# A change to a kernel

A Trainium2 kernel in raw Bass. Each change is traced through the code before it is run; then its result is given, and at the end why.

## The inputs

From the reference program:

~~~python
kernel_name = 'mk_sandwich_d2_jaxref_r8_2c8213'
~~~

The reference program's inputs, by name, type and shape:

~~~text
L0_attn_x: float32 [1, 1024, 256]
L0_attn_w_qkv: float32 [6144, 256]
L0_attn_w_out: float32 [256, 2048]
L0_ffn_W_up: float32 [1024, 256]
L0_ffn_W_gate: float32 [1024, 256]
L0_ffn_W_down: float32 [256, 1024]
L1_attn_Wdq: float32 [64, 256]
L1_attn_Wuq: float32 [256, 64]
L1_attn_Wdkv: float32 [64, 256]
L1_attn_Wuk: float32 [256, 64]
L1_attn_Wuv: float32 [256, 64]
L1_attn_Wo: float32 [256, 256]
L1_ffn_lut: float32 [16]
L1_ffn_gate_idx: int32 [688, 256]
L1_ffn_up_idx: int32 [688, 256]
L1_ffn_down_idx: int32 [256, 688]
~~~

## The kernel

This version passes the check below. Parts that the changes do not touch are left out, as marked.

~~~python
from contextlib import ExitStack
import concourse.bass as bass
from concourse import mybir
F32 = mybir.dt.float32
F32R = mybir.dt.float32r
I32 = mybir.dt.int32
BF16 = mybir.dt.bfloat16
ALU = mybir.AluOpType
ACT = mybir.ActivationFunctionType
AX = mybir.AxisListType
P = 128
NT = 8
D = 256
H0 = 16
NE = 1024
NI = 688
NIP = 768
LN_EPS = 1e-5
Q_EPS = 1e-8
SCALE0 = 128.0 ** -0.5
NEG = -(2.0 ** 100)
class Lane:
    def __init__(self, sem):
        self.sem, self.n, self.items, self.seen = sem, 0, [], {}
    def wait(self, *toks):
        for tok in toks:
            if tok is not None and self.seen.get(tok[0].name, 0) < tok[1]:
                self.seen[tok[0].name] = tok[1]
                self.items.append(lambda e, tok=tok: e.wait_ge(tok[0], tok[1]))
    def do(self, fn, *toks):
        self.wait(*toks)
        self.items.append(fn)
    def op(self, fn, *toks):
        self.wait(*toks)
        self.n += 1
        self.items.append(lambda e: fn(e).then_inc(self.sem, 1))
        return (self.sem, self.n)
    def dma(self, fn, sem, count, *toks):
        self.wait(*toks)
        self.items.append(lambda e: fn(e).then_inc(sem, 16))
        return (sem, 16 * count)
    def last(self):
        return (self.sem, self.n) if self.n else None
def f32(ap):
    return ap.bitcast(F32)
def build(nc, a, out):
    top = ExitStack()
    with top:
        def sem(name):
            return top.enter_context(nc.semaphore(name))
        S, A, V, T, G = (Lane(sem(n)) for n in ("s_sp", "s_act", "s_dve", "s_pe", "s_pool"))
        lanes = (S, A, V, T, G)
        class DmaSem:
            def __init__(self, name):
                self.sem, self.n = sem(name), 0
            def load(self, lane, dst, src, *toks):
                self.n += 1
                prev = (self.sem, 16 * (self.n - 1)) if self.n > 1 else None
                return lane.dma(lambda e: e.dma_start(dst, src), self.sem, self.n, prev, *toks)
        def barrier():
            marks = [l.last() for l in lanes]
            for l in lanes:
                l.wait(*marks)
        def sbuf(ctx, name, shape, dt=F32):
            return ctx.enter_context(nc.sbuf_tensor(name, shape, dt))
        ps = top.enter_context(nc.psum_tensor("ps", [P, 8, 512], F32))
        X = sbuf(top, "X", [P, NT, D])
        XN = sbuf(top, "XN", [P, NT, D])
        XH = sbuf(top, "XH", [P, 2, 1024], F32R)
        XL = sbuf(top, "XL", [P, 2, 1024], F32R)
# ... lines 71 to 76 left out
        mhalf = sbuf(top, "mhalf", [P, NT])
        tern = sbuf(top, "tern", [P, 3, 2048], BF16)
        tsc = sbuf(top, "tsc", [P, 16])
        tsum = sbuf(top, "tsum", [P, 12])
        wgu = sbuf(top, "wgu", [P, 4, NI])
        wdn = sbuf(top, "wdn", [P, 6, D])
        lut = sbuf(top, "lut", [P, 16])
        d_misc = DmaSem("d_misc")
        t_ident = d_misc.load(A, ident[:, :], a["ident"])
        t_lut = d_misc.load(A, lut[:, :], a["lut"].rearrange("(a n) -> a n", a=1).broadcast_to([P, 16]))
        d_x = [DmaSem(f"d_x{i}") for i in range(2)]
        x_v = a["x"].rearrange("a (t p) d -> p (a t) d", p=P)
        t_x = [d_x[i].load(S, X[:, 4 * i:4 * i + 4, :], x_v[:, 4 * i:4 * i + 4, :]) for i in range(2)]
        G.op(lambda e: e.memset(mhalf[:, :], -0.5))
        t_ones = G.op(lambda e: e.memset(ones[:, :], 1.0))
        ln_n = [0]
        ln_done = [None, None]
        def stats(src, ready):
            b = ln_n[0] % 2
            ln_n[0] += 1
            tok = None
            for t in range(NT):
                V.wait(ready[t])
                if ln_done[b]:
                    V.wait(*ln_done[b])
                tok = V.op(lambda e, t=t: e.bn_stats(st[:, b, t, :], src[:, t, :]))
            for t in range(NT):
                tok2 = V.op(lambda e, t=t: e.bn_aggr(mv[:, b, t, :], st[:, b, t, :]), tok)
            tok = V.op(lambda e: e.tensor_scalar(ve[:, b, :], mv[:, b, :, 1], LN_EPS, None, ALU.add), tok2)
            tok = G.op(lambda e: e.tensor_tensor(rs[:, b, :], ve[:, b, :], mhalf[:, :], ALU.pow), tok, t_ones)
            return b, tok
        def normalize(dst, src, t, b, tok):
            return V.op(lambda e: e.tensor_scalar(dst[:, t, :], src[:, t, :], mv[:, b, t, 0:1], rs[:, b, t:t + 1],
                                                  ALU.subtract, ALU.mult), tok)
        def norm_in(ready, before):
# ... lines 112 to 116 left out
            for half in range(2):
                for k in range(2):
                    bank = ps[:, 4 + 2 * half + k, :]
                    for i in range(4):
                        t = 4 * half + i
                        tp = T.op(lambda e, i=i, t=t, bank=bank, k=k: e.transpose(
                            bank[:, i * P:(i + 1) * P], XN[:, t, k * P:(k + 1) * P], ident[:, :]),
                            toks[t], t_ident)
                    cs = slice(half * 512, half * 512 + 512)
                    th = A.op(lambda e, k=k, cs=cs, bank=bank: e.copy(XH[:, k, cs], bank), tp)
                    tl = V.op(lambda e, k=k, cs=cs, bank=bank: e.tensor_tensor(
                        XL[:, k, cs], bank, f32(XH[:, k, cs]), ALU.subtract), th)
                    parts[(k, half)] = tl
            return parts, tp
        def norm_out(src, ready):
            b, tok = stats(src, ready)
            done = []
            n = [normalize(src, src, t, b, tok) for t in range(NT)]
            for t in range(NT):
                done.append(V.op(lambda e, t=t: e.tensor_tensor(X[:, t, :], X[:, t, :], src[:, t, :], ALU.add), n[t]))
            ln_done[b] = [n[-1]]
            return done
        ctx = ExitStack()
        with ctx:
            QH, QL, KH, KL = (sbuf(ctx, n, [P, 2, 1024], F32R) for n in ("QH", "QL", "KH", "KL"))
            VH, VL = (sbuf(ctx, n, [P, 2, NT, 256], F32R) for n in ("VH", "VL"))
# ... lines 143 to 148 left out
            E = sbuf(ctx, "E", [P, 8, 1024])
            EH, EL = (sbuf(ctx, n, [P, 3, 512], F32R) for n in ("EH", "EL"))
            OH, OL = (sbuf(ctx, n, [P, 512], F32R) for n in ("OH", "OL"))
# ... lines 152 to 154 left out
            OT = sbuf(ctx, "OT", [P, 3, 256])
            prw = sbuf(ctx, "prw", [P, 768])
            ptm = sbuf(ctx, "ptm", [P, 2, 768])
            d_wq, d_wv, d_wo, d_pr = (DmaSem(n) for n in ("d_wq", "d_wv", "d_wo", "d_pr"))
            OB = ps[:, 7, :]
            w_n = [0]
            w_free = [None] * 3
            def work():
                i = w_n[0] % 3
                w_n[0] += 1
                T.wait(w_free[i])
                return i, ps[:, 4 + i, :]
            def SB(i):
                return ps[:, 2 * (i % 2):2 * (i % 2) + 2, :].rearrange("p a n -> p (a n)")
# ... lines 169 to 171 left out
            def load_wqk(h):
                ld_wq[h] = d_wq.load(S, wqr[:, :, :], a["wqk"][:, h, :, :], t_wq.get(h - 1))
            def split_wqk(h):
                b = h % 2
                th = A.op(lambda e: e.copy(wqh[:, b, :, :], wqr[:, :, :]), ld_wq[h], p_q.get((h - 2, 1, "mm")))
                t_wq[h] = G.op(lambda e: e.tensor_tensor(wql[:, b, :, :], wqr[:, :, :], f32(wqh[:, b, :, :]),
                                                         ALU.subtract), th)
                if h + 1 < H0:
                    load_wqk(h + 1)
            def load_wv(h):
                ld_wv[h] = d_wv.load(S, wvr[:, :, :], a["wv"][:, h // 2, :, :], t_wv.get(h - 2))
            def split_wv(h):
                th = A.op(lambda e: e.copy(wvh[:, :, :], wvr[:, :, :]), ld_wv[h], p_v.get((h - 2, 3, "mm")))
                t_wv[h] = G.op(lambda e: e.tensor_tensor(wvl[:, :, :], wvr[:, :, :], f32(wvh[:, :, :]),
                                                         ALU.subtract), th)
                if h + 2 < H0:
                    load_wv(h + 2)
            def load_wo(h):
                ld_wo[h] = d_wo.load(S, wor[:, :], a["wo"][:, h, :], t_wo.get(h - 1))
            def split_wo(h):
                b = h % 2
                th = A.op(lambda e: e.copy(woh[:, b, :], wor[:, :]), ld_wo[h], t_out.get((h - 2, 1, 1, "mm")))
                t_wo[h] = G.op(lambda e: e.tensor_tensor(wol[:, b, :], wor[:, :], f32(woh[:, b, :]),
                                                         ALU.subtract), th)
                if h + 1 < H0:
                    load_wo(h + 1)
            xparts = {}
            def three(dst, lh, ll, rh, rl, first, last):
                for i, (l, r) in enumerate(((lh, rh), (lh, rl), (ll, rh))):
                    T.do(lambda e, l=l, r=r, i=i: e.matmul(dst, l, r, start=first and i == 0,
                                                           stop=last and i == 2))
            def inc_last():
                fn = T.items.pop()
                return T.op(fn)
            t_s, t_av_done = {}, {}
            def proj_qk(h, which, half):
                b = h % 2
                cs = slice(half * 512, half * 512 + 512)
                hi, lo = (QH, QL) if which == 0 else (KH, KL)
                w, PB = work()
                T.wait(t_wq[h], xparts[(0, half)], xparts[(1, half)])
                ws = slice(which * P, which * P + P)
                for k in range(2):
                    three(PB, wqh[:, b, k, ws], wql[:, b, k, ws], XH[:, k, cs], XL[:, k, cs], k == 0, k == 1)
                mm = inc_last()
                sc = SCALE0 if which == 0 else 1.0
                prev = t_s.get((2 * (h - 2) + 1, 3))
                th = A.op(lambda e: e.mul(hi[:, b, cs], PB, sc), mm, prev)
                tl = V.op(lambda e: e.scalar_tensor_tensor(out=lo[:, b, cs], in0=PB, scalar=sc, in1=f32(hi[:, b, cs]),
                                                           op0=ALU.mult, op1=ALU.subtract), th, prev)
                w_free[w] = tl
                (p_q if which == 0 else p_k)[(h, half)] = tl
                (p_q if which == 0 else p_k)[(h, half, "mm")] = mm
            def proj_v(h, j):
                b = (h // 2) % 2
# ... lines 227 to 244 left out
            s_n = [0]
            s_free = [None, None]
            def scores(u, j):
                h, half = u // 2, u % 2
# ... lines 249 to 254 left out
                for c in range(2):
                    cs = slice(c * 512, c * 512 + 512)
                    three(sbk[:, cs], QH[:, b, qs], QL[:, b, qs], KH[:, b, cs], KL[:, b, cs], True, True)
                t_s[(u, j)] = mm = inc_last()
                c = 4 * (u % 2) + j
                tm = V.op(lambda e: e.tensor_reduce(nmax[:, c:c + 1], sbk, AX.X, ALU.max, negate=True), mm,
                          t_exp.get((u - 2, j)))
                def expo():
                    s_free[n % 2] = t_exp[(u, j)] = A.op(lambda e: e.activation(
                        E[:, c, :], sbk, ACT.Exp, bias=nmax[:, c:c + 1], scale=1.0, accum_out=rsum[:, c:c + 1]),
                        tm, t_tr.get((u - 2, 7)), t_rinv.get(u - 2))
                return expo
            t_rinv = {}
            t_e = {}
            o_free = [None]
            def turn(u, k):
                w, TB = work()
# ... lines 272 to 277 left out
                r = (8 * u + k) % 3
                prev = t_av.get(8 * u + k - 3)
                th = A.op(lambda e: e.copy(EH[:, r, :], TB), tp, prev)
                t_e[(u, k)] = V.op(lambda e: e.tensor_tensor(EL[:, r, :], TB, f32(EH[:, r, :]), ALU.subtract),
                                   th, prev)
                w_free[w] = t_e[(u, k)]
            t_av = {}
            def attend(u, k):
                h = u // 2
                b, c0 = (h // 2) % 2, (h % 2) * P
                r = (8 * u + k) % 3
                T.wait(t_e[(u, k)], p_v[(h - h % 2, k // 2)])
                if k == 0:
                    T.wait(o_free[0])
                vs = slice(c0, c0 + P)
                three(OB, VH[:, b, k, vs], VL[:, b, k, vs], EH[:, r, :], EL[:, r, :], k == 0, k == 7)
                t_av[8 * u + k] = inc_last()
                if k == 7:
                    t_av_done[u] = t_av[8 * u + k]
            t_oh = {}
            def row_inv(u):
                c = 4 * (u % 2)
                t_rinv[u] = V.op(lambda e: e.reciprocal(rinv[:, c:c + 4], rsum[:, c:c + 4]),
                                 *[t_exp[(u, j)] for j in range(4)], t_scaled.get((u - 2, 3)))
            def finish(u):
                prev = t_out.get((u // 2 if u % 2 else u // 2 - 1, 1 - u % 2, 1, "mm"))
                th = A.op(lambda e: e.copy(OH[:, :], OB), t_av_done[u], prev)
                o_free[0] = t_oh[u] = V.op(lambda e: e.tensor_tensor(OL[:, :], OB, f32(OH[:, :]), ALU.subtract), th, prev)
            acc_tok, t_scaled = {}, {}
            ot_n, ot_free = [0], [None] * 3
            def out_proj(u, g):
                h, half = u // 2, u % 2
                b = h % 2
                w, PB = work()
                T.wait(t_wo[h], t_oh[u])
                for i in range(2):
                    ts = slice((2 * g + i) * P, (2 * g + i + 1) * P)
                    three(PB[:, i * 256:i * 256 + 256], OH[:, ts], OL[:, ts], woh[:, b, :], wol[:, b, :], True, True)
                mm = inc_last()
                t_out[(h, half, g, "mm")] = mm
                for i in range(2):
                    j = 2 * g + i
                    dst = XN[:, 4 * half + j, :]
                    src = PB[:, i * 256:i * 256 + 256]
                    r = rinv[:, 4 * (u % 2) + j:4 * (u % 2) + j + 1]
                    if h == 0:
                        tok = acc_tok[(u, j)] = A.op(lambda e, dst=dst, src=src, r=r: e.mul(dst, src, r),
                                                     mm, t_rinv[u], t_xn_read)
                    else:
                        o = ot_n[0] % 3
                        ot_n[0] += 1
                        tok = A.op(lambda e, o=o, src=src, r=r: e.mul(OT[:, o, :], src, r), mm, t_rinv[u], ot_free[o])
                        ot_free[o] = acc_tok[(u, j)] = G.op(lambda e, o=o, dst=dst: e.tensor_tensor(
                            dst, dst, OT[:, o, :], ALU.add), tok, acc_tok[(u - 2, j)])
                    t_scaled[(u, j)] = tok
                w_free[w] = tok
            prep = []
            t_raw = [None]
            t_sum = []
            def add_sum(m, c):
                def go():
                    b = c % 2
                    buf = (prw, ptm[:, 1, :])[b]
                    ld = d_pr.load(G, buf[:, 0:512], a["tern"][:, m, c * 512:c * 512 + 512], t_sum[-2] if len(t_sum) > 1 else None)
                    t_raw[0] = A.op(lambda e: e.activation(ptm[:, 0, 0:512], buf[:, 0:512], ACT.Abs,
                                                           accum_out=tsum[:, 4 * m + c:4 * m + c + 1]), ld, t_raw[0])
                    t_sum.append(t_raw[0])
                return go
            t_thr = []
            def thresholds():
                w, PB = work()
                T.wait(*t_sum, t_ones)
                mm = T.op(lambda e: e.matmul(PB[:, 0:12], ones[:, :], tsum[:, 0:12], start=True, stop=True))
                v = PB[:, 0:12].rearrange("p (m c) -> p m c", c=4)
                t = V.op(lambda e: e.tensor_reduce(tsc[:, 12:15], v, AX.X, ALU.add), mm)
                w_free[w] = t
                t = V.op(lambda e: e.tensor_scalar(tsc[:, 0:3], tsc[:, 12:15], 1.0 / (D * NE), Q_EPS,
                                                   ALU.mult, ALU.add), t)
                t1 = V.op(lambda e: e.tensor_scalar(tsc[:, 4:7], tsc[:, 0:3], 0.5, None, ALU.mult), t)
                t2 = V.op(lambda e: e.tensor_scalar(tsc[:, 8:11], tsc[:, 0:3], -0.5, None, ALU.mult), t)
                t_thr.extend([t1, t2])
            def add_tern(m, c):
                cs = slice(c * 512, c * 512 + 512)
                def go():
                    ld = d_pr.load(G, prw[:, 0:512], a["tern"][:, m, cs], t_raw[0])
                    lo = V.op(lambda e: e.tensor_scalar(ptm[:, 0, 0:512], prw[:, 0:512], tsc[:, 8 + m:9 + m], None,
                                                        ALU.is_lt), ld, *t_thr, t_raw[0])
                    hi = V.op(lambda e: e.tensor_scalar(ptm[:, 1, 0:512], prw[:, 0:512], tsc[:, 4 + m:5 + m], None,
                                                        ALU.is_gt), t_raw[0])
                    t_raw[0] = G.op(lambda e: e.tensor_tensor(tern[:, m, cs], ptm[:, 1, 0:512], ptm[:, 0, 0:512],
                                                              ALU.subtract), lo, hi)
                return [go]
            tm_free = [None, None]
            def add_lut(dst, src, n):
                ix = prw[:, 0:n].bitcast(I32)
                state = {}
                steps = []
                def first():
                    ld = d_pr.load(G, ix, src, t_raw[0])
                    state["ld"] = ld
                    state["acc"] = V.op(lambda e: e.tensor_scalar(dst, ix, 0.0, lut[:, 0:1], ALU.is_equal, ALU.mult),
                                        ld, t_lut, t_raw[0])
                steps.append(first)
                for v in range(1, 16):
                    def more(v=v):
                        b = v % 2
                        t = V.op(lambda e: e.tensor_scalar(ptm[:, b, 0:n], ix, float(v), lut[:, v:v + 1],
                                                           ALU.is_equal, ALU.mult), state["ld"], tm_free[b], t_raw[0])
                        tm_free[b] = state["acc"] = G.op(lambda e: e.tensor_tensor(dst, dst, ptm[:, b, 0:n], ALU.add),
                                                         t, state["acc"])
                        if v == 15:
                            t_raw[0] = state["acc"]
                    steps.append(more)
                return steps
            sums = [add_sum(m, c) for m in range(3) for c in range(4)]
            for m in range(3):
                for c in range(4):
                    prep += add_tern(m, c)
            for m, nm in enumerate(("gate_idx", "up_idx")):
                for k in range(2):
                    prep += add_lut(wgu[:, 2 * m + k, :], a[nm][:, k, :], NI)
            for c in range(2):
                prep += add_lut(wdn[:, 3 * c:3 * c + 3, :].rearrange("p a n -> p (a n)"),
                                a["down_idx"][:, 3 * c:3 * c + 3, :].rearrange("p a n -> p (a n)"), 3 * D)
            load_wqk(0)
            load_wv(0)
            load_wo(0)
            split_wqk(0)
            split_wv(0)
            split_wo(0)
            split_wqk(1)
            parts, t_xn_read = norm_in([t_x[t // 4] for t in range(NT)], [])
            xparts.update(parts)
            T.wait(*xparts.values())
            for which, half in ((0, 0), (1, 0), (1, 1), (0, 1)):
                proj_qk(0, which, half)
            for j in range(4):
                expo = scores(0, j)
                proj_v(0, j)
                expo()
            row_inv(0)
            split_wqk(2)
            split_wv(2)
            NU = 2 * H0
            order = "S0 T0 A6 T1 A7 F0 S1 T2 X0 A0 T3 S2 A1 O0 T4 X1 A2 S3 T5 O1 A3 T6 A4 X2 T7 A5".split()
            for u in range(NU + 1):
                h, half = u // 2, u % 2
                h2 = h - h % 2
                proj = ([("qk", h2 + 1, 0, 0), ("qk", h2 + 1, 1, 0), ("qk", h2 + 1, 1, 1)],
                        [("qk", h2 + 1, 0, 1), ("qk", h2 + 2, 1, 0), ("qk", h2 + 2, 1, 1)],
                        [("qk", h2 + 2, 0, 0), ("v", h2 + 2, 0), ("v", h2 + 2, 1)],
                        [("qk", h2 + 2, 0, 1), ("v", h2 + 2, 2), ("v", h2 + 2, 3)])[u % 4]
                expo = None
                for what, j in order:
                    j = int(j)
                    before, expo = expo, None
                    if what == "S" and u + 1 < NU:
                        expo = scores(u + 1, j)
                    elif what == "T" and u < NU:
                        turn(u, j)
                    elif what == "A" and j < 6 and u < NU:
                        attend(u, j)
                    elif what == "A" and j >= 6 and u > 0:
                        attend(u - 1, j)
                    elif what == "F" and u > 0:
                        finish(u - 1)
                    elif what == "O" and u > 0:
                        out_proj(u - 1, j)
                    elif what == "X" and proj[j][1] < H0:
                        (proj_qk if proj[j][0] == "qk" else proj_v)(*proj[j][1:])
                    if before:
                        before()
                    if what == "X" or (what, j) == ("T", 6):
                        if u > 5 and prep:
                            left = 4 * (NU - 2 - u) - (j if what == "X" else 3)
                            n = -(-len(prep) // max(1, left))
                            for f in prep[:n]:
                                f()
                            del prep[:n]
                if u + 1 < NU:
                    row_inv(u + 1)
                if u % 4 == 1 and h2 + 3 < H0:
                    split_wqk(h2 + 3)
                if u % 4 == 3 and h2 + 4 < H0:
                    split_wqk(h2 + 4)
                if u % 4 == 0 and u > 0 and h2 + 2 < H0:
                    split_wv(h2 + 2)
                if half == 0 and h + 1 < H0:
                    split_wo(h + 1)
                if 1 <= u < 4:
                    for f in sums[4 * u - 4:4 * u]:
                        f()
                elif u == 5:
                    thresholds()
            assert not prep
            ready = [acc_tok[(NU - 2 + t // 4, t % 4)] for t in range(NT)]
            barrier()
        done = norm_out(XN, ready)
        bank_free = [None] * 8
        def banks_used(first, n, tok):
            for i in range(first, first + n):
                bank_free[i] = tok
        def ffn(ctx, name, ntile, up, gate, scaled, down, done):
            parts, tp = norm_in(done, [])
            SI = sbuf(ctx, name + "si", [P, 3, 512])
            HF = sbuf(ctx, name + "hf", [P, 3, 512])
            HH = sbuf(ctx, name + "hh", [P, ntile, 1024], F32R)
            HL = sbuf(ctx, name + "hl", [P, ntile, 1024], F32R)
            banks_used(4, 4, parts[(1, 1)])
            si_free, hf_free, t_hid = [None] * 3, [None] * 3, {}
            n = 0
            for half in range(2):
                cs = slice(half * 512, half * 512 + 512)
                for e in range(ntile):
                    b = 2 * (n % 4)
                    r = n % 3
                    n += 1
                    T.wait(bank_free[b], bank_free[b + 1], parts[(0, half)], parts[(1, half)])
                    mm = []
                    for o, pairs in ((0, up(e, cs)), (1, gate(e, cs))):
                        for i, (l, rr, need) in enumerate(pairs):
                            T.do(lambda g, l=l, rr=rr, i=i, o=o, b=b, last=len(pairs) - 1: g.matmul(
                                ps[:, b + o, :], l, rr, start=i == 0, stop=i == last), *need)
                        mm.append(T.op(T.items.pop()))
                    sc_s, sc_m = (tsc[:, 0:1], tsc[:, 1:2]) if scaled else (1.0, 1.0)
                    ta = A.op(lambda g, r=r, b=b: g.activation(SI[:, r, :], ps[:, b, :], ACT.Silu, scale=sc_s),
                              mm[0], si_free[r])
                    tv = V.op(lambda g, r=r, b=b: g.scalar_tensor_tensor(
                        out=HF[:, r, :], in0=ps[:, b + 1, :], scalar=sc_m, in1=SI[:, r, :],
                        op0=ALU.mult, op1=ALU.mult), mm[1], ta, hf_free[r])
                    si_free[r] = tv
                    banks_used(b, 2, tv)
                    th = A.op(lambda g, r=r, e=e, cs=cs: g.copy(HH[:, e, cs], HF[:, r, :]), tv)
                    tl = V.op(lambda g, r=r, e=e, cs=cs: g.tensor_tensor(
                        HL[:, e, cs], HF[:, r, :], f32(HH[:, e, cs]), ALU.subtract), th)
                    hf_free[r] = tl
                    t_hid[(e, half)] = tl
            ready = []
            for j in range(4):
                b = 2 * ((n + j) % 4)
                T.wait(bank_free[b])
                for i in range(2):
                    t = 2 * j + i
                    ts = slice(t * P, t * P + P)
                    pairs = [q for e in range(ntile) for q in down(e, HH[:, e, ts], HL[:, e, ts], t_hid[(e, t // 4)])]
                    for q, (l, rr, need) in enumerate(pairs):
                        T.do(lambda g, l=l, rr=rr, q=q, i=i, b=b, last=len(pairs) - 1: g.matmul(
                            ps[:, b, i * 256:i * 256 + 256], l, rr, start=q == 0, stop=q == last), *need)
                mm = T.op(T.items.pop())
                sc = tsc[:, 2:3] if scaled else 1.0
                tok = A.op(lambda g, j=j, b=b: g.mul(XN[:, 2 * j:2 * j + 2, :],
                                                     ps[:, b, :].rearrange("p (i n) -> p i n", i=2), sc), mm, tp)
                banks_used(b, 1, tok)
                ready += [tok, tok]
            return ready
        outer = ExitStack()
        with outer:
            QW = [sbuf(outer, f"QW{i}", [P, 1024], F32R) for i in range(2)]
            KW = [sbuf(outer, f"KW{i}", [P, 1024], F32R) for i in range(2)]
            VW = [sbuf(outer, f"VW{i}", [P, 512], F32R) for i in range(2)]
            DW = [[sbuf(outer, f"DW{m}{i}", [P, 2, P], F32R) for i in range(2)] for m in range(2)]
            pat = sbuf(outer, "pat", [P, 16])
            t_pat = d_misc.load(S, pat[:, :], a["pat"])
            ctx = ExitStack()
            with ctx:
                TU = sbuf(ctx, "TU", [P, 3, 2048], F32R)
                t_tu = [A.op(lambda e, m=m: e.copy(TU[:, m, :], tern[:, m, :])) for m in range(3)]
                wu = sbuf(ctx, "wu", [P, 2, 64])
                wk = sbuf(ctx, "wk", [P, 2, P])
# ... lines 547 to 553 left out
                srcs = ((wu, "l1_wuq"), (wk, "l1_wuk2"), (wq_r, "l1_wdq_rep"), (wu_r, "l1_wuq_rep"),
                        (wv, "l1_wuv2"), (wo_p, "l1_wot"), (dq[0], "l1_wdq2"), (dq[1], "l1_wdkv2"))
                for i, (dst, nm) in enumerate(srcs):
                    d_l1[i % 2].load(S, dst[tuple(slice(None) for _ in dst.shape)], a[nm])
                got = [(d.sem, 16 * d.n) for d in d_l1]
                T.wait(*got)
# ... lines 560 to 581 left out
                for m in range(2):
                    tok = G.op(lambda e, m=m: e.tensor_copy(DW[m][0][:, :, :], dq[m][:, :, :]))
                    t_dw.append(G.op(lambda e, m=m: e.tensor_tensor(DW[m][1][:, :, :], dq[m][:, :, :],
                                                                    f32(DW[m][0][:, :, :]), ALU.subtract), tok))
                def proj0(m):
                    w = TU[:, m, :].rearrange("p (k n) -> p k n", k=2)
                    def pairs(e, cs):
                        return [(w[:, k, e * P:e * P + P], x[:, k, cs], [t_tu[m]]) for k in range(2) for x in (XH, XL)]
                    return pairs
                dn0 = TU[:, 2, :].rearrange("p (e n) -> p e n", e=8)
# ... lines 592 to 596 left out
            with ctx:
                mask = sbuf(ctx, "mask", [P, 1024])
                CS = [sbuf(ctx, f"CS{m}", [P, 1024], F32R) for m in range(2)]
                VX = sbuf(ctx, "VX", [P, NT, 512])
                Q = sbuf(ctx, "Q", [P, 2, 1024], F32R)
                Q2 = sbuf(ctx, "Q2", [P, 2, 1024], F32R)
                K = sbuf(ctx, "K", [P, 8, 1024], F32R)
                R1 = sbuf(ctx, "R1", [P, 1024], F32R)
                NM = sbuf(ctx, "NM", [P, 2, NT, P])
                ET = sbuf(ctx, "ET", [P, 6, 1024])
                YS = sbuf(ctx, "YS", [P, 1024])
                rr = sbuf(ctx, "rr", [P, 32])
                t_mask = d_misc.load(S, mask[:, :], a["mask"])
                t_z = [G.op(lambda e: e.memset(VX[:, :, :], 0.0)), G.op(lambda e: e.memset(NM[:, :, :, :], 0.0))]
                vx4 = VX[:, :, :].rearrange("p t (h c) -> p t h c", h=16)
                t_z.append(G.op(lambda e: e.memset(vx4[:, :, :, 0], 1.0), t_z[0]))
                parts, tp = norm_in(done, [])
                t_xn_read = tp
                PAIR = [ps[:, 2 * i:2 * i + 2, :].rearrange("p a n -> p (a n)") for i in range(3)]
                YB = ps[:, 6:8, :].rearrange("p a n -> p (a n)")
                pair_free = [None] * 3
                pair_n = [0]
                T.wait(*parts.values())
                def pair():
                    i = pair_n[0] % 3
                    pair_n[0] += 1
                    T.wait(pair_free[i])
                    return i
                t_cs = {}
                r1_free = [None]
                for m in range(2):
                    i = pair()
                    T.wait(t_dw[m])
                    for half in range(2):
                        cs = slice(half * 512, half * 512 + 512)
                        for k in range(2):
                            three(PAIR[i][:, cs], DW[m][0][:, k, :], DW[m][1][:, k, :], XH[:, k, cs], XL[:, k, cs],
                                  k == 0, k == 1)
                    mm = inc_last()
# ... lines 636 to 641 left out
                for t2 in range(4):
# ... lines 643 to 651 left out
                    for c in range(2):
                        src = PAIR[i][:, c * 512:c * 512 + 512].rearrange("p (h c) -> p h c", h=16)
                        tok = A.op(lambda e, t=2 * t2 + c, src=src: e.copy(vx4[:, t, :, 1:17], src[:, :, 1:17]),
                                   mm, *t_z)
                    t_vx.append(tok)
                    pair_free[i] = tok
                t_q, t_k, t_q2, t_stt, t_st = {}, {}, {}, {}, {}
                def project(p, which, hh=0):
                    i = pair()
                    w = (QW, KW)[which]
                    T.wait(t_cs[which], t_qw if which == 0 else t_kw)
                    for half in range(2):
                        cs = slice(half * 512, half * 512 + 512)
                        for q in range(2):
                            T.do(lambda e, q=q, cs=cs: e.matmul(PAIR[i][:, cs], w[q][:, p * P:p * P + P],
                                                                CS[which][:, cs], start=q == 0, stop=q == 1))
                    mm = inc_last()
                    for hh in range(1 if which == 0 else 2):
                        c = 2 if which == 0 else 4 + 3 * hh
                        h = 2 * p + hh
                        if which == 0:
                            dst, prev = Q[:, p % 2, :], t_q2.get(p - 2)
                            tok = A.op(lambda e, c=c: e.activation(R1[:, :], PAIR[i], ACT.Identity, scale=pat[:, c:c + 1]),
                                       mm, r1_free[0])
                        else:
                            dst, prev = K[:, h % 8, :], t_st.get((h - 8, 7))
                            tok = A.op(lambda e, c=c: e.activation(R1[:, :], PAIR[i], ACT.Identity,
# ... lines 679 to 683 left out
                        if which == 0:
                            t_q[p] = tok
                        else:
                            t_k[h] = tok
                    pair_free[i] = tok
                def cut(w):
                    if w == 640:
                        return 128, [(128, 384), (512, 256)]
                    return 0, [(c, min(512, w - c)) for c in range(0, w, 512)]
                t_max, t_nmt = {}, {}
                def row_max(h, i8):
# ... lines 695 to 702 left out
                    mm = inc_last()
                    src = PAIR[i][:, o:o + w]
                    col = 48 + 64 * hh
                    t_max[(h, i8)] = pair_free[i] = V.op(lambda e: e.tensor_tensor_reduce(
                        src, src, mask[:, 1024 - w:1024], 1.0, -3.0e38, ALU.add, ALU.max,
                        NM[:, p % 2, i8, col:col + 1]), mm, t_mask, t_z[1], t_nmt.get(p - 2))
                def shift(p):
                    i = pair()
                    T.wait(*[t_max[(2 * p + hh, i8)] for hh in range(2) for i8 in range(8)])
                    for i8 in range(8):
                        T.do(lambda e, i8=i8: e.transpose(PAIR[i][:, i8 * P:i8 * P + P], NM[:, p % 2, i8, :], ident[:, :]))
                    t_nmt[p] = mm = inc_last()
                    t_q2[p] = pair_free[i] = V.op(lambda e: e.tensor_tensor(
                        Q2[:, p % 2, :], f32(Q[:, p % 2, :]), PAIR[i], ALU.subtract), mm,
                        t_st.get((2 * p - 4, 7)), t_st.get((2 * p - 3, 7)))
                et_free = [None] * 6
                et_n = [0]
                t_et = {}
                def weights(h, k):
# ... lines 722 to 732 left out
                    et_n[0] += 1
                    valid = 128 if k == 7 else o
                    src = PAIR[i][:, valid:valid + w]
                    pair_free[i] = te = A.op(lambda e: e.activation(ET[:, r, 0:w], src, ACT.Exp), mm, et_free[r])
                    tok = G.op(lambda e: e.affine_select(out=ET[:, r, 0:P], in_=ET[:, r, 0:P], compare_op=ALU.is_ge,
                                                         fill=0.0, base=0, pattern=[[1, P]], channel_multiplier=-1), te)
                    t_et[(h, k)] = (r, tok, te)
                t_ys = [None]
                t_yb = [None]
                def combine(g, k):
                    mm = {}
# ... lines 744 to 762 left out
                def finish1(g, mm):
# ... lines 764 to 770 left out
                    r4 = rr[:, :].rearrange("p (t j) -> p t j", t=8)
                    tok = V.op(lambda e: e.reciprocal(r4, y[:, :, :, 0]), mm, t_y[-1] if t_y else None)
                    dst = XN[:, :, 64 * g:64 * g + 64].rearrange("p t (j c) -> p t j c", j=4)
                    src1 = rr[:, :].rearrange("p (t j a) -> p t j a", t=8, a=1).broadcast_to([P, 8, 4, 16])
                    tok = pair_free[i] = V.op(lambda e: e.tensor_tensor(dst, y[:, :, :, 1:17], src1, ALU.mult),
                                              tok, t_xn_read)
                    t_y.append(tok)
                t_y = []
                def stage1(g):
                    ops = []
                    for p in (2 * g, 2 * g + 1):
                        ops.append(lambda p=p: project(p, 0))
                        ops.append(lambda p=p: project(p, 1))
                        for i8 in range(8):
                            for hh in range(2):
                                ops.append(lambda p=p, hh=hh, i8=i8: row_max(2 * p + hh, i8))
                    return ops
                for f in stage1(0):
                    f()
                for g in range(4):
                    shift(2 * g)
                    shift(2 * g + 1)
                    nxt = stage1(g + 1) if g < 3 else []
                    for k in range(8):
                        for j in range(4):
                            weights(4 * g + j, k)
                            if nxt:
                                nxt.pop(0)()
                            if j == 1 and k > 0:
                                combine(g, k - 1)
                    for f in nxt:
# ... lines 802 to 804 left out
                ready = [t_y[-1]] * NT
                banks_used(0, 8, None)
                barrier()
        done = norm_out(XN, ready)
        ctx = ExitStack()
        with ctx:
            GU = [sbuf(ctx, f"GU{i}", [P, 4, NIP], F32R) for i in range(2)]
            DN = [sbuf(ctx, f"DN{i}", [P, 6, D], F32R) for i in range(2)]
            t_w = []
            for i in range(2):
                t_w.append(G.op(lambda e, i=i: e.memset(f32(GU[i][:, :, NI:NIP]), 0.0)))
            for m in range(4):
                tok = A.op(lambda e, m=m: e.copy(GU[0][:, m, 0:NI], wgu[:, m, :]))
                t_w.append(G.op(lambda e, m=m: e.tensor_tensor(GU[1][:, m, 0:NI], wgu[:, m, :], f32(GU[0][:, m, 0:NI]),
                                                               ALU.subtract), tok))
            tok = A.op(lambda e: e.copy(DN[0][:, :, :], wdn[:, :, :]))
            t_dn = G.op(lambda e: e.tensor_tensor(DN[1][:, :, :], wdn[:, :, :], f32(DN[0][:, :, :]), ALU.subtract), tok)
            def proj1(m):
                def pairs(e, cs):
                    es = slice(e * P, e * P + P)
                    return [(w[:, 2 * m + k, es], x[:, k, cs], t_w[0:2] + [t_w[2 + 2 * m + k]]) for k in range(2)
                            for w, x in ((GU[0], XH), (GU[0], XL), (GU[1], XH))]
                return pairs
# ... lines 828 to 834 left out
        for i in range(2):
            tok = d_out.load(S, o_v[:, 4 * i:4 * i + 4, :], X[:, 4 * i:4 * i + 4, :], *done[4 * i:4 * i + 4])
        S.wait(tok)
        block = top.enter_context(nc.Block())
        @block.sync
        def _(e):
            for f in S.items:
                f(e)
        @block.scalar
        def _(e):
            for f in A.items:
                f(e)
        @block.vector
        def _(e):
            for f in V.items:
                f(e)
        @block.tensor
        def _(e):
            for f in T.items:
                f(e)
        @block.gpsimd
        def _(e):
            for f in G.items:
                f(e)
def arrange(inp):
# ... lines 860 to 865 left out
    r["wo"] = c(np.asarray(inp["L0_attn_w_out"]).T.reshape(H0, P, D).transpose(1, 0, 2))
    tern = [np.asarray(inp["L0_ffn_W_up"]).T.reshape(2, P, NE).transpose(1, 0, 2).reshape(P, 2048),
            np.asarray(inp["L0_ffn_W_gate"]).T.reshape(2, P, NE).transpose(1, 0, 2).reshape(P, 2048),
            np.asarray(inp["L0_ffn_W_down"]).T.reshape(8, P, D).transpose(1, 0, 2).reshape(P, 2048)]
    r["tern"] = c(np.stack(tern, 1))
    r["lut"] = c(inp["L1_ffn_lut"])
    for n in ("gate_idx", "up_idx"):
        r[n] = c(np.asarray(inp["L1_ffn_" + n]).T.reshape(2, P, NI).transpose(1, 0, 2))
    dn = np.zeros((NIP, D), np.asarray(inp["L1_ffn_down_idx"]).dtype)
    dn[:NI] = np.asarray(inp["L1_ffn_down_idx"]).T
    r["down_idx"] = c(dn.reshape(6, P, D).transpose(1, 0, 2))
    g = {n: np.asarray(inp["L1_attn_" + n]) for n in ("Wdq", "Wuq", "Wdkv", "Wuk", "Wuv", "Wo")}
    def rows(w):
        return w.reshape(2, P, w.shape[1]).transpose(1, 0, 2)
    def twice(w):
        return np.concatenate([w, w], -1)
# ... lines 882 to 897 left out
    mask = np.zeros((P, 1024), np.float32)
    mask[:, 896:] = np.where(np.arange(P)[:, None] >= np.arange(P)[None, :], 0.0, NEG)
    r["mask"] = mask
    pat = np.zeros((P, 16), np.float32)
# ... lines 902 to 914 left out
def kernel(**inputs):
# ... lines 916 to 922 left out
    for name, v in laid.items():
        arrays[f"in_{name}"] = v
        aps[name] = nc.dram_tensor(f"in_{name}", v.shape, _mybir.dt.from_np(v.dtype), kind="ExternalInput").ap()
    out = nc.dram_tensor("out_0", (1, 1024, 256), F32, kind="ExternalOutput").ap()
# ... lines 927 to 930 left out
~~~

## The check

Each version is built for the chip and then run in the instruction-level simulator with its race detector on. The run must end, and the outputs must be finite and agree with the reference within bounds. A version can fail by a data race, a semaphore race, a deadlock, NaN or inf, wrong values, a read of memory that it has not written, or a refusal by the build. The simulator fills memory that was never written with NaN and refuses most reads of bytes that still belong to an earlier tile.

## Change 1, to the kernel above

~~~diff
--- before.py
+++ after.py
@@ -335,14 +335,17 @@
             t_raw = [None]
             t_sum = []
             def add_sum(m, c):
-                def go():
-                    b = c % 2
-                    buf = (prw, ptm[:, 1, :])[b]
-                    ld = d_pr.load(G, buf[:, 0:512], a["tern"][:, m, c * 512:c * 512 + 512], t_sum[-2] if len(t_sum) > 1 else None)
+                buf = (prw, ptm[:, 1, :])[c % 2]
+                state = {}
+                def load():
+                    state["ld"] = d_pr.load(G, buf[:, 0:512], a["tern"][:, m, c * 512:c * 512 + 512],
+                                            t_sum[-1] if t_sum else None)
+                def total():
                     t_raw[0] = A.op(lambda e: e.activation(ptm[:, 0, 0:512], buf[:, 0:512], ACT.Abs,
-                                                           accum_out=tsum[:, 4 * m + c:4 * m + c + 1]), ld, t_raw[0])
+                                                           accum_out=tsum[:, 4 * m + c:4 * m + c + 1]),
+                                    state["ld"], t_raw[0])
                     t_sum.append(t_raw[0])
-                return go
+                return load, total
             t_thr = []
             def thresholds():
                 w, PB = work()
@@ -358,26 +361,28 @@
                 t_thr.extend([t1, t2])
             def add_tern(m, c):
                 cs = slice(c * 512, c * 512 + 512)
+                state = {}
+                def load():
+                    state["ld"] = d_pr.load(G, prw[:, 0:512], a["tern"][:, m, cs], t_raw[0])
                 def go():
-                    ld = d_pr.load(G, prw[:, 0:512], a["tern"][:, m, cs], t_raw[0])
                     lo = V.op(lambda e: e.tensor_scalar(ptm[:, 0, 0:512], prw[:, 0:512], tsc[:, 8 + m:9 + m], None,
-                                                        ALU.is_lt), ld, *t_thr, t_raw[0])
+                                                        ALU.is_lt), state["ld"], *t_thr, t_raw[0])
                     hi = V.op(lambda e: e.tensor_scalar(ptm[:, 1, 0:512], prw[:, 0:512], tsc[:, 4 + m:5 + m], None,
                                                         ALU.is_gt), t_raw[0])
                     t_raw[0] = G.op(lambda e: e.tensor_tensor(tern[:, m, cs], ptm[:, 1, 0:512], ptm[:, 0, 0:512],
                                                               ALU.subtract), lo, hi)
-                return [go]
+                return [load, go]
             tm_free = [None, None]
             def add_lut(dst, src, n):
                 ix = prw[:, 0:n].bitcast(I32)
                 state = {}
                 steps = []
+                def load():
+                    state["ld"] = d_pr.load(G, ix, src, t_raw[0])
                 def first():
-                    ld = d_pr.load(G, ix, src, t_raw[0])
-                    state["ld"] = ld
                     state["acc"] = V.op(lambda e: e.tensor_scalar(dst, ix, 0.0, lut[:, 0:1], ALU.is_equal, ALU.mult),
-                                        ld, t_lut, t_raw[0])
-                steps.append(first)
+                                        state["ld"], t_lut, t_raw[0])
+                steps += [load, first]
                 for v in range(1, 16):
                     def more(v=v):
                         b = v % 2
@@ -390,15 +395,21 @@
                     steps.append(more)
                 return steps
             sums = [add_sum(m, c) for m in range(3) for c in range(4)]
+            prep.append(sums[0][0])
+            for i in range(1, 12):
+                prep.append(lambda i=i: (sums[i][0](), sums[i - 1][1]()))
+            prep.append(sums[11][1])
+            tables = [(wgu[:, 2 * m + k, :], a[nm][:, k, :], NI) for m, nm in enumerate(("gate_idx", "up_idx"))
+                      for k in range(2)]
+            tables += [(wdn[:, 3 * c:3 * c + 3, :].rearrange("p a n -> p (a n)"),
+                        a["down_idx"][:, 3 * c:3 * c + 3, :].rearrange("p a n -> p (a n)"), 3 * D) for c in range(2)]
+            prep += add_lut(*tables[0])
+            prep.append(thresholds)
             for m in range(3):
                 for c in range(4):
                     prep += add_tern(m, c)
-            for m, nm in enumerate(("gate_idx", "up_idx")):
-                for k in range(2):
-                    prep += add_lut(wgu[:, 2 * m + k, :], a[nm][:, k, :], NI)
-            for c in range(2):
-                prep += add_lut(wdn[:, 3 * c:3 * c + 3, :].rearrange("p a n -> p (a n)"),
-                                a["down_idx"][:, 3 * c:3 * c + 3, :].rearrange("p a n -> p (a n)"), 3 * D)
+            for t in tables[1:]:
+                prep += add_lut(*t)
             load_wqk(0)
             load_wv(0)
             load_wo(0)
@@ -448,7 +459,7 @@
                     if before:
                         before()
                     if what == "X" or (what, j) == ("T", 6):
-                        if u > 5 and prep:
+                        if u > 0 and prep:
                             left = 4 * (NU - 2 - u) - (j if what == "X" else 3)
                             n = -(-len(prep) // max(1, left))
                             for f in prep[:n]:
@@ -464,11 +475,6 @@
                     split_wv(h2 + 2)
                 if half == 0 and h + 1 < H0:
                     split_wo(h + 1)
-                if 1 <= u < 4:
-                    for f in sums[4 * u - 4:4 * u]:
-                        f()
-                elif u == 5:
-                    thresholds()
             assert not prep
             ready = [acc_tok[(NU - 2 + t // 4, t % 4)] for t in range(NT)]
             barrier()
~~~

### Trace

1. The hunks, in order.
 - `add_sum`: one `go` becomes `load` (DMA on G, `d_pr`, into `prw` or `ptm[:, 1, :]`) and `total` (ScalarE Abs, writing `ptm[:, 0, 0:512]` and one column of `tsum`). The load's wait changes from `t_sum[-2]` to `t_sum[-1]`.
 - `add_tern`: the `prw` load becomes a step of its own, with the token kept in `state["ld"]`.
 - `add_lut`: the same split. `steps += [load, first]` gives 17 steps a table.
 - The `prep` list: 13 sum steps, table 0, `thresholds`, 12 tern pairs, then tables 1 to 5.
 - The pump now starts at `u > 0` rather than `u > 5`.
 - The block that ran the sums at u = 1..3 and `thresholds` at u = 5 is removed.

2. Sum pipeline, buffers. `sums` index is 4m+c, and `buf` is chosen by `c % 2`, which equals index parity because 4m is even. Even indices use `prw`, odd ones use `ptm[:, 1, :]`. Does `t_sum[-1]` still name the last reader of the buffer being refilled? Trips:
 - `sums[0][0]`: `t_sum` is empty, the token is None, and `prw` has no earlier user.
 - i=1: load 1 comes before total 0, so `t_sum` is still empty. It fills `ptm[:, 1]`, its first use. Total 0 then reads `prw` and writes `ptm[:, 0]`.
 - i=2: `t_sum` holds total 0. Load 2 into `prw` waits for total 0, the reader of `prw`.
 - i=7: `t_sum` holds totals 0..5. Load 7 waits for total 5, the same odd buffer.
 - i=11: it waits for total 9, and then total 10 is issued. The last item is total 11.
 The old code had one more total in the list at load time, so its -2 and the new -1 both name total i-2.

3. Load i in flight beside total i-1: the load writes one of `prw`/`ptm[:, 1]`, while the total reads the other and writes `ptm[:, 0]`. The byte ranges are disjoint. Two successive totals both write `ptm[:, 0]`; `state["ld"], t_raw[0]` makes the later one wait for the earlier one's increment.

4. Semaphore `d_pr`. Can total i-1 pass its wait through load i's increments? Load i-1 is number n=i and total i-1 waits for 16·i. Load i is issued on G only after `prev = (self.sem, 16 * (self.n - 1))`, which is 16·i. Thus no increment of load i exists before load i-1 has fully landed. The Trainium skill's DMA page warns about two DMAs in flight sharing one semaphore; here only one is in flight at a time. The dictionary key is set by `load` before `total` runs, since item i-1 precedes item i.

5. Sums to table 0. `load` in `add_lut` writes `prw[:, 0:688]` with `t_raw[0]` = total 11. The last reader of `prw` was total 10, which total 11 waited for. `first` writes `wgu[:, 0, :]` after `state["ld"], t_lut, t_raw[0]`. `t_lut` is the second `d_misc` load, value 32; the next `d_misc` load, `t_pat`, is issued on S after the barrier, so `lut` being read earlier in time than before is covered.

6. Table steps. `more(1)` writes `ptm[:, 1, 0:688]`, last read by total 11: `tm_free[1]` is None, yet the wait list ends in `t_raw[0]`, which is total 11. `more(2)` writes `ptm[:, 0]`, last written by total 11, and the same token covers it. `more(3)` waits for `tm_free[1]`, the G add of v=1. `more(15)` waits for the add of v=13 and sets `t_raw[0]` to the add of v=15, which itself waited for the add of v=14 through `state["acc"]`. All vector reads of `ix` precede that add through `t`, whether directly or through the chain.

7. `thresholds` inside the pump. It needs all twelve `tsum` columns, and `T.wait(*t_sum, t_ones)` is evaluated when called. By then table 0 has been pumped, so `t_sum` has 12 entries. With 13 + 17 = 30 items ahead, two a slot from u=1 X0, it runs around the 16th slot, u=4. Could its matmul in mid-unit disturb an open accumulation? `work()` gives bank 4, 5 or 6, while `attend` accumulates in `OB` = bank 7 and scores use banks 0-3. The PSUM page limits what `start=True` clears to its own bank and quadrants. Each other printed `work()` user finishes its groups inside its call, and the pump runs after that call and after `before()`.

8. Slot release: `thresholds` waits for `w_free[i]` before its matmul and sets `w_free[w] = t`, the vector reduce that reads `PB`. The reduce waits for `mm`. The next holder waits for it, so one extra rotation of the three slots matters nowhere in the printed code. `inc_last` pops the final T item; the threshold matmul is added by `T.op` outside any `three`/`inc_last` pair, so it is not popped by mistake. `proj_v` and `turn` are partly left out and are not guessed at.

9. Terns. `*t_thr` is expanded when `go` runs; `thresholds` sits before the first tern in `prep`, so both tokens are present. First tern: its load waits for table 0's final add, so `prw` is free. `lo` writes `ptm[:, 0]` after `state["ld"]` and `t_raw[0]`, and `hi` writes `ptm[:, 1]` after `t_raw[0]`. `hi` names no load token, but `lo`'s wait stands earlier on V and holds that sequencer. The G subtract waits for `lo` and `hi` and becomes `t_raw[0]`; the next load waits for it, so `prw` is no longer being read. Between a `load` and its `go`, nothing else in the pump moves `t_raw[0]`.

10. Terns to table 1: its load waits for the last subtract. `more(1)` finds `tm_free` holding table 0 adds, and `t_raw[0]` adds the subtract that read both halves of `ptm`. That closes it.

11. Pump count. Items: 13 + 17 + 1 + 24 + 85 = 140. At u=1, X0: left = 4·29 − 0 = 116, n = 2. At u=29, T6: left = 4·1 − 3 = 1, so everything left is pumped. T6 precedes X2 in `order`, which makes `left` uneven, but `left` = 1 at T6 has already emptied `prep` before X2. `assert not prep` holds.

12. Could the earlier start deadlock? Every token passed to a lane comes from an item already emitted, and each lane executes in emission order, so the emission order itself satisfies every wait. G may stall on an A total, and A on a G load, but always on an earlier one. This answers the removed block too: its waits travel with the moved closures.

13. Names and bounds: the comprehension binds its own `m`, `nm` and `k`; the build-level `i` is frozen by `lambda i=i`. Destination and source shapes in `tables` are those of the old calls (688 and 768 wide). No SBUF is added. Final readers of `tern`, `wgu` and `wdn` come after `barrier()`, whose marks include the last G adds.

14. Weighing: no hazard was found on the printed lines. The riskiest new access is load i into `prw`/`ptm[:, 1]` issued ahead of total i-1; `t_sum[-1] if t_sum else None` closes it, since it names total i-2 at that point. The forecast is that the version passes.

Verdict before the run: it passes the check (chance of passing: 94 in 100).

### Result

The version passed the check.

## Why change 1 passed

A near version failed with a data race:

~~~text
RaceCondition: Single-core race (core 0)
READ(prw) without proper synchronization with prior op WRITE(prw) that updates d_pr to 48, but this READ only waited on d_pr >= 16. The prior op is SDMA packets on SWDGE queue 0 (qPoolDynamic) engines 0,1,2,3,4,5,6,7,8,9,10,11,12,13,14,15 (#2 on engine 0).
Prior Instruction I-10713 :  PL DMACopy wait:S[d_pr]>=32 out=[dt.float32@prw_set:[[768, 128], [1, 512]]] in=[dt.float32@in_tern_set+1024:[[6144, 128], [1, 512]]] queue=qPoolDynamic mode=Copy oob_is_err=True cce_op=AluOpType.bypass single_packet=False ant_dge_precooked=False  update:S[d_pr]+=16
[cut]
~~~

From that version to this one:

~~~diff
--- before.py
+++ after.py
@@ -340,5 +340,5 @@
                 def load():
                     state["ld"] = d_pr.load(G, buf[:, 0:512], a["tern"][:, m, c * 512:c * 512 + 512],
-                                            t_sum[-2] if len(t_sum) > 1 else None)
+                                            t_sum[-1] if t_sum else None)
                 def total():
                     t_raw[0] = A.op(lambda e: e.activation(ptm[:, 0, 0:512], buf[:, 0:512], ACT.Abs,
~~~

The easiest place to break was the refill of a sum buffer. The new pump item calls `sums[i][0]()` before `sums[i - 1][1]()`, so when load i is built the newest entry in `t_sum` is total i-2. Parity `c % 2` makes that total the last reader of the buffer load i overwrites. `t_sum[-1] if t_sum else None` names exactly it. The old order had already appended total i-1, so there `t_sum[-2]` named the same total.

The near version kept `t_sum[-2] if len(t_sum) > 1 else None` with the new order. At load 2 the list holds only total 0, so the token is None. The message shows that load: I-10713 writes `prw` from `in_tern_set+1024` (m = 0, c = 2), waits only `d_pr` >= 32 and raises it to 48. The READ that waited for `d_pr` >= 16 is total 0. A load's own predecessor wait proves that load 1 landed, not that ScalarE finished reading `prw`. Later loads would name total i-3, a reader of the other buffer.

The deciding rule, from code and message: where the buffer's last reader is a compute instruction, as ScalarE's total is here, a refill must wait for its completion; the count of the loads, `d_pr`, says nothing of it.

On a chip. No chip run of this version is shown, and a pass in the simulator leaves that open.

The trace in hindsight. The forecast was right. Step 2 decided it: the trips i=2, 7 and 11 give totals 0, 5 and 9, and the near version's race falls at the first of them. Recounted: 13 + 17 + 1 + 24 + 85 = 140 items, `left` = 116 at u=1 X0, thresholds as item 31 in the 16th slot at u=4; `d_pr` 16·i for total i-1. Step 8 left `proj_v` and `turn` unjudged as partly left out; the pass shows that the simulator met no fault in their use of `work()` slots. The pass also settles, in the simulator only, the earlier `thresholds` matmul and the pump's early start.

To carry over. When a load is moved ahead of the previous consumer in a two-buffer pipeline, recount every relative index such as `t_sum[-2]` at the moment the load is built, and check on the first refill that it names that buffer's last reader rather than None.
